# Two layers: linear attention with experts, windowed attention with routed token block

A Trainium2 kernel in Tile, and a series of changes to it. Each change is traced through the code, then its result is given.

The first layer normalises 16 blocks of 128 tokens, sums keys times values in four PSUM tiles, and then handles blocks of 512 tokens with linear attention, a shared expert and 16 routed experts. The second layer ranks tokens by `score`, gathers the best 256 through one-hot matmuls into `xs`, and runs a small transformer block on them. It then computes windowed attention for all tokens and adds the block's `delta` back through one-hot matmuls in `output`. Matmuls and transposes run on the Tensor engine, elementwise work is shared by Vector, Scalar and GpSimd, and sync and Scalar queues load and store. Tiles live in pools opened and closed per phase, and semaphores generated from each tile's writers and readers order the engines.

## The inputs

The reference program's inputs, by name, type and shape:

~~~text
L0_attn_hidden_states: float32 [1, 2048, 512]
L0_attn_q_w: float32 [512, 512]
L0_attn_q_b: float32 [512]
L0_attn_k_w: float32 [512, 512]
L0_attn_k_b: float32 [512]
L0_attn_v_w: float32 [512, 512]
L0_attn_v_b: float32 [512]
L0_attn_o_w: float32 [512, 512]
L0_attn_o_b: float32 [512]
L0_ffn_sw1: float32 [256, 512]
L0_ffn_swg: float32 [256, 512]
L0_ffn_sw2: float32 [512, 256]
L0_ffn_rw1: float32 [16, 256, 128]
L0_ffn_rwg: float32 [16, 256, 128]
L0_ffn_rw2: float32 [16, 128, 256]
L0_ffn_Wg: float32 [16, 512]
L0_ffn_Wdown: float32 [128, 512]
L0_ffn_Wup: float32 [512, 128]
L0_ffn_biases: float32 [16]
L1_attn_w_qkv: float32 [512, 1536]
L1_attn_w_out: float32 [512, 512]
L1_attn_q_gamma: float32 [32]
L1_attn_k_gamma: float32 [32]
L1_ffn_w_router: float32 [512]
L1_ffn_wq: float32 [512, 2048]
L1_ffn_bq: float32 [2048]
L1_ffn_wk: float32 [512, 1024]
L1_ffn_bk: float32 [1024]
L1_ffn_wv: float32 [512, 1024]
L1_ffn_bv: float32 [1024]
L1_ffn_wo: float32 [2048, 512]
L1_ffn_w_gate: float32 [512, 2048]
L1_ffn_w_up: float32 [512, 2048]
L1_ffn_w_down: float32 [2048, 512]
L1_ffn_ln1_w: float32 [512]
L1_ffn_ln2_w: float32 [512]
~~~

## The kernel

This version passes the check below.

~~~python
import math
from contextlib import ExitStack
import numpy as np
import concourse.bass as bass
import concourse.tile as tile
from concourse import mybir
from concourse._compat import with_exitstack
from concourse.masks import make_block_diagonal, make_identity
F32 = mybir.dt.float32
AF = mybir.ActivationFunctionType
ALU = mybir.AluOpType
AX = mybir.AxisListType
PSUM = bass.MemoryType.PSUM
P = 128
T = 2048
NT = T // P
D = 512
NC = D // P
HEADS, HD = 16, 32
TB = 512
NTB = T // TB
E, TOPK, LAT, HID = 16, 8, 128, 256
WIN = 1024
NWB = WIN // P + 1
K2 = T // 8
NH2, NKV2, HD2 = 16, 8, 128
INTER = 2048
NEG = -1e30
LOW = -3e38
@with_exitstack
def two_layer_kernel(ctx: ExitStack, tc: tile.TileContext, a: dict, out: bass.AP):
    nc = tc.nc
    V, S, G, PE = nc.vector, nc.scalar, nc.gpsimd, nc.tensor
    cpool = ctx.enter_context(tc.tile_pool(name="consts", bufs=1))
    keep = ctx.enter_context(tc.tile_pool(name="keep", bufs=1))
    def const(shape, name, pool=cpool):
        return pool.tile(shape, F32, tag=name, name=name)
    ident = const([P, P], "ident")
    make_identity(nc, ident)
    eps5 = const([P, 1], "eps5")
    G.memset(eps5, 1e-5)
    eps6 = const([P, 1], "eps6")
    G.memset(eps6, 1e-6)
    x = const([P, NT, D], "x", keep)
    mv2 = const([P, NT, 2], "mv2", keep)
    rstd2 = const([P, NT], "rstd2", keep)
    def load(eng, dst, src):
        eng.dma_start(out=dst, in_=src)
    def layernorm_stats(pool, dst, src, name):
        st = pool.tile([P, 6], F32, tag="bnst", name=name)
        V.bn_stats(out=st, in_=src)
        V.bn_aggr(out=dst, in_=st)
    def rsqrt_into(dst, var, eps, scale=1.0):
        S.activation(dst, var, AF.Sqrt, bias=eps, scale=scale)
        V.reciprocal(dst, dst)
    def transpose4(pool, src_of, dst, name, copy):
        tp = pool.tile([P, NC, P], F32, tag="tr", name=name)
        for c in range(NC):
            PE.transpose(tp[:, c, :], src_of(c), ident)
        copy(dst, tp)
    def vcopy(o, i):
        V.tensor_copy(o, i)
    def scopy(o, i):
        S.copy(o, i)
    with ExitStack() as l0:
        w0 = l0.enter_context(tc.tile_pool(name="w0", bufs=1))
        def weight(name, shape, src, eng, pool=w0):
            t = const(shape, name, pool)
            load(eng, t, src)
            return t
        xnT = const([P, NC, T], "xnT", w0)
        w_all = const([P, NT, E], "w_all", w0)
        bd = const([P, NC, P], "bd", w0)
        bdz = const([P, NC, P], "bdz", w0)
        with ExitStack() as p1:
            w1 = p1.enter_context(tc.tile_pool(name="w1", bufs=1))
            wk1 = p1.enter_context(tc.tile_pool(name="wk1", bufs=2))
            ps_kv = p1.enter_context(tc.tile_pool(name="ps_kv", bufs=1, space=PSUM))
            ps1 = p1.enter_context(tc.tile_pool(name="ps1", bufs=2, space=PSUM))
            for t in range(NT):
                load(nc.sync, x[:, t, :], a["x"][t * P : (t + 1) * P, :])
            kc = "(c p) o -> p c o"
            k_wT = weight("k_wT", [P, NC, D], a["k_wT"].rearrange(kc, p=P), S, w1)
            v_wT = weight("v_wT", [P, NC, D], a["v_wT"].rearrange(kc, p=P), S, w1)
            WgT = weight("WgT", [P, NC, E], a["WgT"].rearrange(kc, p=P), S)
            kb = weight("kb", [P, D], a["k_b"].partition_broadcast(P), S, w1)
            vb = weight("vb", [P, D], a["v_b"].partition_broadcast(P), S, w1)
            ob = weight("ob", [P, D], a["o_b"].partition_broadcast(P), S, w1)
            rb = weight("rb", [P, E], a["rbias"].partition_broadcast(P), S)
            q_b = weight("q_b", [P, NC], a["q_b"], S)
            q_wT = weight("q_wT", [P, NC, D], a["q_wT"].rearrange(kc, p=P), nc.sync)
            WdT = weight("WdT", [P, NC, LAT], a["WdT"].rearrange(kc, p=P), nc.sync)
            sw1T = weight("sw1T", [P, NC, HID], a["sw1T"].rearrange(kc, p=P), nc.sync)
            swgT = weight("swgT", [P, NC, HID], a["swgT"].rearrange(kc, p=P), nc.sync)
            rw1T = weight("rw1T", [P, E, HID], a["rw1T"], nc.sync)
            rwgT = weight("rwgT", [P, E, HID], a["rwgT"], nc.sync)
            rw2T = weight(
                "rw2T", [P, 2, E, LAT], a["rw2T"].rearrange("(b p) e l -> p b e l", p=P), nc.sync
            )
            o_wT = weight("o_wT", [P, NC, D], a["o_wT"].rearrange(kc, p=P), nc.sync)
            sw2T = weight("sw2T", [P, 2, D], a["sw2T"].rearrange(kc, p=P), nc.sync)
            WuT = weight("WuT", [P, D], a["WuT"], nc.sync)
            bmask = const([P, P], "bmask", w1)
            make_block_diagonal(nc, bmask, HD)
            mv = const([P, NT, 2], "mv", w1)
            rstd = const([P, NT], "rstd", w1)
            logits = const([P, NT, E], "logits", w1)
            for t in range(NT):
                layernorm_stats(wk1, mv[:, t, :], x[:, t, :], f"st_{t}")
                if t % 4 == 3:
                    rsqrt_into(rstd[:, t - 3 : t + 1], mv[:, t - 3 : t + 1, 1], eps5)
            kv = [ps_kv.tile([P, P + 1], F32, tag=f"kv{g}", name=f"kv{g}") for g in range(NC)]
            for t in range(NT):
                tok = slice(t * P, (t + 1) * P)
                xn = wk1.tile([P, D], F32, tag="xn", name=f"xn_{t}")
                V.tensor_scalar(
                    xn, x[:, t, :], mv[:, t, 0:1], rstd[:, t : t + 1], ALU.subtract, ALU.mult
                )
                G.tensor_tensor(x[:, t, :], x[:, t, :], ob, ALU.add)
                transpose4(
                    ps1, lambda c: xn[:, c * P : (c + 1) * P], xnT[:, :, tok], f"tr_{t}", scopy
                )
                pk = ps1.tile([P, D], F32, tag="mm", name=f"pk_{t}")
                for c in range(NC):
                    PE.matmul(pk, xnT[:, c, tok], k_wT[:, c, :], start=c == 0, stop=c == NC - 1)
                kk = wk1.tile([P, D], F32, tag="kk", name=f"kk_{t}")
                V.tensor_tensor(kk, pk, kb, ALU.add)
                pv = ps1.tile([P, D], F32, tag="mm", name=f"pv_{t}")
                for c in range(NC):
                    PE.matmul(pv, xnT[:, c, tok], v_wT[:, c, :], start=c == 0, stop=c == NC - 1)
                vv = wk1.tile([P, NC, P + 1], F32, tag="vv", name=f"vv_{t}")
                G.memset(vv[:, :, P : P + 1], 1.0)
                V.tensor_tensor(
                    vv[:, :, 0:P],
                    pv.rearrange("p (g e) -> p g e", g=NC),
                    vb.rearrange("p (g e) -> p g e", g=NC),
                    ALU.add,
                )
                ke = wk1.tile([P, D], F32, tag="ke", name=f"ke_{t}")
                V.tensor_scalar_min(ke, kk, 0.0)
                S.activation(ke, ke, AF.Exp)
                V.scalar_tensor_tensor(kk, kk, 0.0, ke, ALU.max, ALU.add)
                for g in range(NC):
                    PE.matmul(
                        kv[g], kk[:, g * P : (g + 1) * P], vv[:, g, :],
                        start=t == 0, stop=t == NT - 1,
                    )
                pg = ps1.tile([P, E], F32, tag="tr", name=f"pg_{t}")
                for c in range(NC):
                    PE.matmul(pg, xnT[:, c, tok], WgT[:, c, :], start=c == 0, stop=c == NC - 1)
                vcopy(logits[:, t, :], pg)
            for g in range(NC):
                V.tensor_tensor(bd[:, g, :], kv[g][:, 0:P], bmask, ALU.mult)
                ks = wk1.tile([P, 1], F32, tag="ks", name=f"ks_{g}")
                vcopy(ks, kv[g][:, P : P + 1])
                V.tensor_scalar_mul(bdz[:, g, :], bmask, ks)
            tie = const([P, E, E], "tie", w1)
            G.memset(tie, 1.0)
            G.affine_select(
                out=tie, in_=tie, pattern=[[1, E], [-1, E]], compare_op=ALU.is_gt, fill=0.0,
                base=0, channel_multiplier=0,
            )
            prob = const([P, NT, E], "prob", w1)
            S.activation(prob, logits, AF.Sigmoid)
            sc = const([P, NT, E], "sc", w1)
            V.tensor_tensor(sc, prob, rb.unsqueeze(1).to_broadcast([P, NT, E]), ALU.add)
            rank = const([P, NT, E], "rank", w1)
            for t in range(NT):
                other = sc[:, t, :].unsqueeze(1).to_broadcast([P, E, E])
                own = sc[:, t, :].unsqueeze(2).to_broadcast([P, E, E])
                gt = wk1.tile([P, E, E], F32, tag="gt", name=f"gt_{t}")
                eq = wk1.tile([P, E, E], F32, tag="eq", name=f"eq_{t}")
                V.tensor_tensor(gt, other, own, ALU.is_gt)
                V.tensor_tensor(eq, other, own, ALU.is_equal)
                V.tensor_tensor(eq, eq, tie, ALU.mult)
                V.tensor_tensor(gt, gt, eq, ALU.add)
                V.tensor_reduce(rank[:, t, :], gt, AX.X, ALU.add)
            V.scalar_tensor_tensor(prob, rank, TOPK - 0.5, prob, ALU.is_lt, ALU.mult)
            psm = const([P, NT], "psm", w1)
            V.tensor_reduce(psm, prob, AX.X, ALU.add)
            V.reciprocal(psm, psm)
            V.scalar_tensor_tensor(
                w_all, prob, 2.5, psm.unsqueeze(2).to_broadcast([P, NT, E]), ALU.mult, ALU.mult
            )
        with ExitStack() as p3:
            wk = p3.enter_context(tc.tile_pool(name="wk3", bufs=2))
            ps_acc = p3.enter_context(tc.tile_pool(name="ps_acc", bufs=1, space=PSUM))
            ps_w = p3.enter_context(tc.tile_pool(name="ps_w", bufs=1, space=PSUM))
            ps = p3.enter_context(tc.tile_pool(name="ps3", bufs=6, space=PSUM))
            def mm(name):
                return ps.tile([P, TB], F32, tag="mm", name=name)
            def glu(pa, pg, dst, name):
                r = wk.tile([P, TB], F32, tag="r", name=f"r_{name}")
                S.activation(r, pg, AF.Relu)
                S.activation(r, r, AF.Square)
                V.tensor_tensor(dst, pa, r, ALU.mult)
            for b in range(NTB):
                cols = slice(b * TB, (b + 1) * TB)
                atT = wk.tile([P, NC, TB], F32, tag="atT", name=f"atT_{b}", bufs=1)
                for g in range(NC):
                    pq = mm(f"pq_{b}_{g}")
                    for c in range(NC):
                        PE.matmul(
                            pq, q_wT[:, c, g * P : (g + 1) * P], xnT[:, c, cols],
                            start=c == 0, stop=c == NC - 1,
                        )
                    qe = wk.tile([P, TB], F32, tag="qe", name=f"qe_{b}_{g}")
                    V.tensor_scalar(qe, pq, q_b[:, g : g + 1], 0.0, ALU.add, ALU.min)
                    qr = wk.tile([P, TB], F32, tag="qr", name=f"qr_{b}_{g}")
                    S.activation(qr, pq, AF.Relu, bias=q_b[:, g : g + 1])
                    S.activation(qe, qe, AF.Exp)
                    V.tensor_tensor(qe, qe, qr, ALU.add)
                    pz = mm(f"pz_{b}_{g}")
                    PE.matmul(pz, bdz[:, g, :], qe, start=True, stop=True)
                    pn = mm(f"pn_{b}_{g}")
                    PE.matmul(pn, bd[:, g, :], qe, start=True, stop=True)
                    V.tensor_scalar_add(qr, pz, 1e-6)
                    V.reciprocal(qr, qr)
                    V.tensor_tensor(atT[:, g, :], pn, qr, ALU.mult)
                pl = mm(f"pl_{b}")
                for c in range(NC):
                    PE.matmul(pl, WdT[:, c, :], xnT[:, c, cols], start=c == 0, stop=c == NC - 1)
                xl = wk.tile([P, TB], F32, tag="xl", name=f"xl_{b}")
                scopy(xl, pl)
                sh = wk.tile([P, 2, TB], F32, tag="sh", name=f"sh_{b}", bufs=1)
                for j in range(2):
                    hb = slice(j * P, (j + 1) * P)
                    pa, pg = mm(f"sa_{b}_{j}"), mm(f"sg_{b}_{j}")
                    for wT, pp in ((swgT, pg), (sw1T, pa)):
                        for c in range(NC):
                            PE.matmul(
                                pp, wT[:, c, hb], xnT[:, c, cols], start=c == 0, stop=c == NC - 1
                            )
                    glu(pa, pg, sh[:, j, :], f"s{b}_{j}")
                acc = ps_acc.tile([P, TB], F32, tag="acc", name=f"acc_{b}")
                for e in range(E):
                    pw = ps_w.tile([P, TB], F32, tag="pw", name=f"pw_{b}_{e}")
                    for i in range(TB // P):
                        t = b * (TB // P) + i
                        PE.transpose(
                            pw[:, i * P : (i + 1) * P],
                            w_all[:, t, e : e + 1].to_broadcast([P, P]),
                            ident,
                        )
                    xw = wk.tile([P, TB], F32, tag="xw", name=f"xw_{b}_{e}")
                    V.tensor_tensor(xw, pw, xl, ALU.mult)
                    for j in range(2):
                        hb = slice(j * P, (j + 1) * P)
                        pg = mm(f"eg_{b}_{e}_{j}")
                        PE.matmul(pg, rwgT[:, e, hb], xl, start=True, stop=True)
                        pa = mm(f"ea_{b}_{e}_{j}")
                        PE.matmul(pa, rw1T[:, e, hb], xw, start=True, stop=True)
                        h = wk.tile([P, TB], F32, tag="h", name=f"h_{b}_{e}_{j}", bufs=3)
                        glu(pa, pg, h, f"e{b}_{e}_{j}")
                        PE.matmul(
                            acc, rw2T[:, j, e, :], h,
                            start=e == 0 and j == 0, stop=e == E - 1 and j == 1,
                        )
                accT = wk.tile([P, TB], F32, tag="accT", name=f"accT_{b}")
                scopy(accT, acc)
                for i in range(TB // P):
                    t = b * (TB // P) + i
                    tok = slice(i * P, (i + 1) * P)
                    po = mm(f"po_{b}_{i}")
                    for g in range(NC):
                        PE.matmul(po, atT[:, g, tok], o_wT[:, g, :], start=g == 0, stop=False)
                    for j in range(2):
                        PE.matmul(po, sh[:, j, tok], sw2T[:, j, :], start=False, stop=False)
                    PE.matmul(po, accT[:, tok], WuT, start=False, stop=True)
                    V.tensor_tensor(x[:, t, :], po, x[:, t, :], ALU.add)
                    layernorm_stats(wk, mv2[:, t, :], x[:, t, :], f"st2_{t}")
    l1 = ctx.enter_context(tc.tile_pool(name="l1", bufs=1))
    mask = const([P, NWB, P], "mask", l1)
    G.memset(mask, 0.0)
    G.affine_select(
        out=mask[:, 0, :], in_=mask[:, 0, :], pattern=[[1, P]], compare_op=ALU.is_ge, fill=NEG,
        base=0, channel_multiplier=-1,
    )
    G.affine_select(
        out=mask[:, NWB - 1, :], in_=mask[:, NWB - 1, :], pattern=[[-1, P]],
        compare_op=ALU.is_ge, fill=NEG, base=0, channel_multiplier=1,
    )
    score = const([P, NT], "score", l1)
    delta = const([P, 2, D], "delta", l1)
    posrow = const([P, T], "posrow", l1)
    slot = const([P, 2], "slot", l1)
    G.iota(slot, pattern=[[P, 2]], base=0, channel_multiplier=1,
           allow_small_or_imprecise_dtypes=True)
    wqp = ExitStack()
    wq_pool = wqp.enter_context(tc.tile_pool(name="wqp", bufs=1, side="right"))
    w_qkv = const([P, NC, 3 * D], "w_qkv", wq_pool)
    for j in range(3):
        load(
            S, w_qkv[:, :, j * D : (j + 1) * D],
            a["w_qkv"][:, j * D : (j + 1) * D].rearrange("(c p) o -> p c o", p=P),
        )
    rsqrt_into(rstd2, mv2[:, :, 1], eps5)
    with ExitStack() as p5:
        f5 = p5.enter_context(tc.tile_pool(name="f5", bufs=1))
        fw = p5.enter_context(tc.tile_pool(name="fw", bufs=4))
        def stream(src, name):
            t = fw.tile([P, NC, D], F32, tag="fw", name=name)
            load(nc.sync, t, src.rearrange("(c p) o -> p c o", p=P))
            return t
        xs = const([P, 2, D], "xs", f5)
        rope2 = const([P, 2, P], "rope2", f5)
        gate = const([P, 2], "gate", f5)
        lnw = const([P, 2, NC], "lnw", f5)
        load(S, lnw[:, 0, :], a["ln1_w"])
        load(S, lnw[:, 1, :], a["ln2_w"])
        with ExitStack() as p5a:
            r5 = p5a.enter_context(tc.tile_pool(name="r5", bufs=1))
            wk = p5a.enter_context(tc.tile_pool(name="wk5", bufs=2))
            ps = p5a.enter_context(tc.tile_pool(name="ps5", bufs=2, space=PSUM))
            ps_g = p5a.enter_context(tc.tile_pool(name="ps_g", bufs=1, space=PSUM))
            AUXW = P + 3
            aux = const([P, NT, AUXW], "aux", r5)
            load(S, aux[:, :, 0:P], a["rope2"].rearrange("(t p) d -> p t d", p=P))
            vcopy(aux[:, :, P + 1], mv2[:, :, 0])
            vcopy(aux[:, :, P + 2], rstd2)
            before = const([P, P], "before", r5)
            G.memset(before, 1.0)
            G.affine_select(
                out=before, in_=before, pattern=[[-1, P]], compare_op=ALU.is_gt, fill=0.0,
                base=0, channel_multiplier=1,
            )
            after = const([P, P], "after", r5)
            G.memset(after, 1.0)
            G.affine_select(
                out=after, in_=after, pattern=[[1, P]], compare_op=ALU.is_gt, fill=0.0,
                base=0, channel_multiplier=-1,
            )
            ones = const([P, P], "ones", r5)
            G.memset(ones, 1.0)
            places = const([P, K2], "places", r5)
            G.iota(places, pattern=[[1, K2]], base=0, channel_multiplier=0,
                   allow_small_or_imprecise_dtypes=True)
            def to_rows(dst, cols, name):
                for q in range(NT // 4):
                    tp = ps.tile([P, 4 * P], F32, tag="row", name=f"{name}_{q}")
                    for i in range(4):
                        t = 4 * q + i
                        PE.transpose(
                            tp[:, i * P : (i + 1) * P],
                            cols[:, t : t + 1].to_broadcast([P, P]), ident,
                        )
                    scopy(dst[:, q * 4 * P : (q + 1) * 4 * P], tp)
            wr = const([P, D], "wr", r5)
            load(S, wr, a["w_router"].partition_broadcast(P))
            for t in range(NT):
                xn = wk.tile([P, D], F32, tag="xn", name=f"xnr_{t}")
                V.tensor_scalar(
                    xn, x[:, t, :], mv2[:, t, 0:1], rstd2[:, t : t + 1], ALU.subtract, ALU.mult
                )
                V.scalar_tensor_tensor(
                    xn, xn, 1.0, wr, ALU.mult, ALU.mult, accum_out=score[:, t : t + 1]
                )
            vcopy(aux[:, :, P], score)
            srow = const([P, T], "srow", r5)
            to_rows(srow, score, "srow")
            cnt = const([P, NT, 3], "cnt", r5)
            G.memset(cnt, 0.0)
            for t in range(NT):
                own = score[:, t : t + 1]
                j1 = wk.tile([P, T], F32, tag="j1", name=f"j1_{t}", bufs=1)
                if t > 0:
                    V.tensor_scalar(
                        j1[:, 0 : t * P], srow[:, 0 : t * P], own, None, ALU.is_ge, ALU.add,
                        accum_out=cnt[:, t, 0:1],
                    )
                if t < NT - 1:
                    V.tensor_scalar(
                        j1[:, (t + 1) * P : T], srow[:, (t + 1) * P : T], own, None, ALU.is_gt,
                        ALU.add, accum_out=cnt[:, t, 1:2],
                    )
                mine = srow[:, t * P : (t + 1) * P]
                j2 = j1[:, t * P : (t + 1) * P]
                V.scalar_tensor_tensor(j2, mine, own, before, ALU.is_equal, ALU.mult)
                V.scalar_tensor_tensor(
                    j2, mine, own, j2, ALU.is_gt, ALU.add, accum_out=cnt[:, t, 2:3]
                )
            sel = const([P, NT], "sel", r5)
            V.tensor_reduce(sel, cnt, AX.X, ALU.add)
            V.tensor_scalar(sel, sel, K2 - 0.5, None, ALU.is_lt)
            inc = const([P, NT], "inc", r5)
            V.tensor_tensor_scan(inc, ones[:, 0:NT], sel, 0.0, ALU.mult, ALU.add)
            V.tensor_tensor(inc, inc, sel, ALU.subtract)
            pp = ps.tile([P, NT], F32, tag="row", name="pplace")
            PE.matmul(pp, after, sel, start=True, stop=False)
            PE.matmul(pp, ones, inc, start=False, stop=True)
            pos = const([P, NT], "pos", r5)
            V.scalar_tensor_tensor(pos, pp, 1.0, sel, ALU.add, ALU.mult)
            V.tensor_scalar_add(pos, pos, -1.0)
            to_rows(posrow, pos, "prow")
            gx = [ps_g.tile([P, D], F32, tag=f"gx{j}", name=f"gx{j}") for j in range(2)]
            ga = [ps_g.tile([P, AUXW], F32, tag=f"ga{j}", name=f"ga{j}") for j in range(2)]
            for t in range(NT):
                hot = wk.tile([P, K2], F32, tag="hot", name=f"hot_{t}")
                V.tensor_scalar(hot, places, pos[:, t : t + 1], None, ALU.is_equal)
                for j in range(2):
                    w = hot[:, j * P : (j + 1) * P]
                    PE.matmul(gx[j], w, x[:, t, :], start=t == 0, stop=t == NT - 1)
                    PE.matmul(ga[j], w, aux[:, t, :], start=t == 0, stop=t == NT - 1)
            for j in range(2):
                st = wk.tile([P, 3], F32, tag="st", name=f"gst_{j}")
                vcopy(st, ga[j][:, P : P + 3])
                vcopy(rope2[:, j, :], ga[j][:, 0:P])
                S.activation(gate[:, j : j + 1], st[:, 0:1], AF.Sigmoid)
                V.tensor_scalar(
                    xs[:, j, :], gx[j], st[:, 1:2], st[:, 2:3], ALU.subtract, ALU.mult
                )
        wk = p5.enter_context(tc.tile_pool(name="wk6", bufs=2))
        ps_a = p5.enter_context(tc.tile_pool(name="ps_a6", bufs=1, space=PSUM))
        ps = p5.enter_context(tc.tile_pool(name="ps6", bufs=4, space=PSUM))
        ps_t = p5.enter_context(tc.tile_pool(name="ps_t6", bufs=2, space=PSUM))
        def rms_norm_T(src, which, name):
            hT = wk.tile([P, NC, K2], F32, tag="hT", name=f"hT_{name}", bufs=1)
            for j in range(2):
                ss = wk.tile([P, 1], F32, tag="ss", name=f"ss_{name}_{j}")
                h = wk.tile([P, D], F32, tag="hn", name=f"hn_{name}_{j}")
                S.activation(h, src[:, j, :], AF.Square, accum_out=ss)
                rsqrt_into(ss, ss, eps6, 1.0 / D)
                V.tensor_scalar_mul(h, src[:, j, :], ss)
                tp = ps_t.tile([P, NC, P], F32, tag="tr", name=f"trh_{name}_{j}")
                for c in range(NC):
                    PE.transpose(tp[:, c, :], h[:, c * P : (c + 1) * P], ident)
                V.tensor_tensor(
                    hT[:, :, j * P : (j + 1) * P], tp,
                    lnw[:, which].unsqueeze(2).to_broadcast([P, NC, P]), ALU.mult,
                )
            return hT
        def project(hT, wt, j, bias, dst, name):
            pj = ps.tile([P, D], F32, tag="mm", name=name)
            for c in range(NC):
                PE.matmul(
                    pj, hT[:, c, j * P : (j + 1) * P], wt[:, c, :], start=c == 0, stop=c == NC - 1
                )
            V.tensor_tensor(dst, pj, bias, ALU.add)
        hT = rms_norm_T(xs, 0, "a")
        NHC = D // HD2
        q2T = const([P, NH2, K2], "q2T", f5)
        k2T = const([P, NKV2, K2], "k2T", f5)
        v2 = const([P, 2, NKV2 * HD2], "v2", f5)
        HH2 = HD2 // 2
        def rope_project(w_in, b_in, n_heads, dstT, name):
            for ch in range(n_heads // NHC):
                cs = slice(ch * D, (ch + 1) * D)
                wt = stream(w_in[:, cs], f"{name}w_{ch}")
                bt = wk.tile([P, D], F32, tag="bt", name=f"{name}b_{ch}")
                load(S, bt, b_in[cs].partition_broadcast(P))
                for j in range(2):
                    qv = wk.tile([P, NHC, HD2], F32, tag="qv", name=f"{name}v_{ch}_{j}")
                    project(
                        hT, wt, j, bt, qv.rearrange("p h d -> p (h d)"), f"{name}p_{ch}_{j}"
                    )
                    cos = rope2[:, j, 0:HH2].unsqueeze(1)
                    sin = rope2[:, j, HH2:P].unsqueeze(1)
                    r1 = wk.tile([P, NHC, HD2], F32, tag="r1", name=f"{name}r1_{ch}_{j}")
                    r2 = wk.tile([P, NHC, HD2], F32, tag="r2", name=f"{name}r2_{ch}_{j}")
                    half = [P, NHC, HH2]
                    lo, hi = slice(0, HH2), slice(HH2, HD2)
                    for s in (lo, hi):
                        V.tensor_tensor(
                            r1[:, :, s], qv[:, :, s], cos.to_broadcast(half), ALU.mult
                        )
                    V.tensor_tensor(r2[:, :, lo], qv[:, :, hi], sin.to_broadcast(half), ALU.mult)
                    V.tensor_tensor(r2[:, :, hi], qv[:, :, lo], sin.to_broadcast(half), ALU.mult)
                    V.tensor_tensor(r1[:, :, lo], r1[:, :, lo], r2[:, :, lo], ALU.subtract)
                    V.tensor_tensor(r1[:, :, hi], r1[:, :, hi], r2[:, :, hi], ALU.add)
                    transpose4(
                        ps_t, lambda c: r1[:, c, :],
                        dstT[:, ch * NHC : (ch + 1) * NHC, j * P : (j + 1) * P],
                        f"{name}t_{ch}_{j}", scopy,
                    )
        rope_project(a["wk"], a["bk"], NKV2, k2T, "k2")
        for ch in range(NKV2 * HD2 // D):
            cs = slice(ch * D, (ch + 1) * D)
            wt = stream(a["wv"][:, cs], f"v2w_{ch}")
            bt = wk.tile([P, D], F32, tag="bt", name=f"v2b_{ch}")
            load(S, bt, a["bv"][cs].partition_broadcast(P))
            for j in range(2):
                project(hT, wt, j, bt, v2[:, j, cs], f"v2p_{ch}_{j}")
        rope_project(a["wq"], a["bq"], NH2, q2T, "q2")
        oT = const([P, NH2, K2], "oT", f5)
        for h in range(NH2):
            kvh = h // (NH2 // NKV2)
            for j in range(2):
                n = (j + 1) * P
                pS = ps.tile([P, K2], F32, tag="mm", name=f"s2_{h}_{j}")
                PE.matmul(
                    pS[:, :n], q2T[:, h, j * P : (j + 1) * P], k2T[:, kvh, 0:n],
                    start=True, stop=True,
                )
                pr = wk.tile([P, K2], F32, tag="pr", name=f"pr_{h}_{j}")
                mx = wk.tile([P, 3], F32, tag="mx", name=f"mx_{h}_{j}")
                V.tensor_tensor_reduce(
                    pr[:, :n], pS[:, :n],
                    mask[:, NWB - 1 - j : NWB, :].rearrange("p b k -> p (b k)"),
                    1.0 / math.sqrt(HD2), LOW, ALU.add, ALU.max, mx[:, 0:1],
                )
                V.tensor_scalar_mul(mx[:, 1:2], mx[:, 0:1], -1.0)
                S.activation(
                    pr[:, :n], pr[:, :n], AF.Exp, bias=mx[:, 1:2], accum_out=mx[:, 2:3]
                )
                V.reciprocal(mx[:, 0:1], mx[:, 2:3])
                V.tensor_scalar_mul(pr[:, :n], pr[:, :n], mx[:, 0:1])
                tp = ps_t.tile([P, 2, P], F32, tag="tr", name=f"trp_{h}_{j}")
                for b in range(j + 1):
                    PE.transpose(tp[:, b, :], pr[:, b * P : (b + 1) * P], ident)
                pT = wk.tile([P, 2, P], F32, tag="pT", name=f"pT_{h}_{j}")
                scopy(pT[:, : j + 1, :], tp[:, : j + 1, :])
                po = ps.tile([P, P], F32, tag="mm", name=f"o2_{h}_{j}")
                for b in range(j + 1):
                    PE.matmul(
                        po, v2[:, b, kvh * HD2 : (kvh + 1) * HD2], pT[:, b, :],
                        start=b == 0, stop=b == j,
                    )
                vcopy(oT[:, h, j * P : (j + 1) * P], po)
        ao = const([P, 2, D], "ao", f5)
        pa = [ps_a.tile([P, D], F32, tag=f"acc{j}", name=f"pao_{j}") for j in range(2)]
        for ch in range(NH2 // NC):
            wt = stream(a["wo"][ch * D : (ch + 1) * D, :], f"wo_{ch}")
            for i in range(NC):
                h = ch * NC + i
                for j in range(2):
                    PE.matmul(
                        pa[j], oT[:, h, j * P : (j + 1) * P], wt[:, i, :],
                        start=h == 0, stop=h == NH2 - 1,
                    )
        for j in range(2):
            scopy(ao[:, j, :], pa[j])
            V.tensor_tensor(xs[:, j, :], xs[:, j, :], ao[:, j, :], ALU.add)
        hT = rms_norm_T(xs, 1, "b")
        pm = [ps_a.tile([P, D], F32, tag=f"acc{j}", name=f"pm_{j}") for j in range(2)]
        NFC = INTER // D
        for ch in range(NFC):
            cs = slice(ch * D, (ch + 1) * D)
            wg = stream(a["w_gate"][:, cs], f"wg_{ch}")
            wu = stream(a["w_up"][:, cs], f"wu_{ch}")
            wd = stream(a["w_down"][cs, :], f"wd_{ch}")
            for i in range(NC):
                fs = slice(i * P, (i + 1) * P)
                pg = ps.tile([P, K2], F32, tag="mm", name=f"mg_{ch}_{i}")
                for c in range(NC):
                    PE.matmul(pg, wg[:, c, fs], hT[:, c, :], start=c == 0, stop=c == NC - 1)
                pu = ps.tile([P, K2], F32, tag="mm", name=f"mu_{ch}_{i}")
                for c in range(NC):
                    PE.matmul(pu, wu[:, c, fs], hT[:, c, :], start=c == 0, stop=c == NC - 1)
                sg = wk.tile([P, K2], F32, tag="sg", name=f"sg_{ch}_{i}")
                S.activation(sg, pg, AF.Silu)
                V.tensor_tensor(sg, pu, sg, ALU.mult)
                for j in range(2):
                    PE.matmul(
                        pm[j], sg[:, j * P : (j + 1) * P], wd[:, i, :],
                        start=ch == 0 and i == 0, stop=ch == NFC - 1 and i == NC - 1,
                    )
        for j in range(2):
            V.tensor_tensor(delta[:, j, :], pm[j], ao[:, j, :], ALU.add)
            V.tensor_scalar_mul(delta[:, j, :], delta[:, j, :], gate[:, j : j + 1])
    qkv = ctx.enter_context(tc.tile_pool(name="qkv", bufs=1))
    qT = const([P, NC, T], "qT", qkv)
    kT = const([P, NC, T], "kT", qkv)
    v = const([P, NT, D], "v", qkv)
    with ExitStack() as p4:
        w4 = p4.enter_context(tc.tile_pool(name="w4", bufs=1))
        wk = p4.enter_context(tc.tile_pool(name="wk4", bufs=2))
        ps_t = p4.enter_context(tc.tile_pool(name="ps_t4", bufs=2, space=PSUM))
        ps = p4.enter_context(tc.tile_pool(name="ps4", bufs=2, space=PSUM))
        cosg = const([P, NT, 2, HD], "cosg", w4)
        sing = const([P, NT, 2, HD], "sing", w4)
        gam = const([P, 2, 2, HD], "gam", w4)
        HH = HD // 2
        for j, n in enumerate(("q_gamma", "k_gamma")):
            load(S, cosg[:, :, j, :], a["cos1"].rearrange("(t p) d -> p t d", p=P))
            load(S, sing[:, :, j, :], a["sin1"].rearrange("(t p) d -> p t d", p=P))
            load(S, gam[:, 0, j, :], a[n].partition_broadcast(P))
            load(S, gam[:, 1, j, 0:HH], a[n][HH:HD].partition_broadcast(P))
            load(S, gam[:, 1, j, HH:HD], a[n][0:HH].partition_broadcast(P))
        for j, tab in enumerate((cosg, sing)):
            V.tensor_tensor(
                tab, tab, gam[:, j].unsqueeze(1).to_broadcast([P, NT, 2, HD]), ALU.mult
            )
        for t in range(NT):
            tok = slice(t * P, (t + 1) * P)
            xn = wk.tile([P, D], F32, tag="xn", name=f"xn2_{t}")
            V.tensor_scalar(
                xn, x[:, t, :], mv2[:, t, 0:1], rstd2[:, t : t + 1], ALU.subtract, ALU.mult
            )
            xnt = wk.tile([P, NC, P], F32, tag="xnt", name=f"xnt_{t}")
            transpose4(ps_t, lambda c: xn[:, c * P : (c + 1) * P], xnt, f"tr2_{t}", scopy)
            pp = []
            for j in range(3):
                pj = ps.tile([P, D], F32, tag=f"p{j}", name=f"p{j}_{t}")
                for c in range(NC):
                    PE.matmul(
                        pj, xnt[:, c, :], w_qkv[:, c, j * D : (j + 1) * D],
                        start=c == 0, stop=c == NC - 1,
                    )
                pp.append(pj)
            scopy(v[:, t, :], pp[2])
            qk = wk.tile([P, 2, HEADS, HD], F32, tag="qk", name=f"qk_{t}")
            t1 = wk.tile([P, 2, HEADS, HD], F32, tag="t1", name=f"t1_{t}", bufs=1)
            rr = wk.tile([P, 2, HEADS], F32, tag="rr", name=f"rr_{t}")
            for j in range(2):
                S.activation(t1[:, j].rearrange("p h d -> p (h d)"), pp[j], AF.Square)
            V.tensor_reduce(rr, t1, AX.X, ALU.add)
            rsqrt_into(rr, rr, eps6, 1.0 / HD)
            for j in range(2):
                V.tensor_tensor(
                    qk[:, j], pp[j].rearrange("p (h d) -> p h d", d=HD),
                    rr[:, j].unsqueeze(2).to_broadcast([P, HEADS, HD]), ALU.mult,
                )
            V.tensor_tensor(
                t1, qk, cosg[:, t].unsqueeze(2).to_broadcast([P, 2, HEADS, HD]), ALU.mult
            )
            t2 = wk.tile([P, 2, HEADS, HD], F32, tag="t2", name=f"t2_{t}", bufs=1)
            for lo, src in ((0, HH), (HH, 0)):
                V.tensor_tensor(
                    t2[:, :, :, lo : lo + HH], qk[:, :, :, src : src + HH],
                    sing[:, t, :, lo : lo + HH].unsqueeze(2).to_broadcast([P, 2, HEADS, HH]),
                    ALU.mult,
                )
            V.tensor_tensor(qk, t1, t2, ALU.add)
            for j, (dst, cp) in enumerate(((qT, scopy), (kT, vcopy))):
                transpose4(
                    ps_t,
                    lambda g: qk[:, j, 4 * g : 4 * g + 4, :].rearrange("p h d -> p (h d)"),
                    dst[:, :, tok], f"trqk_{t}_{j}", cp,
                )
    wqp.close()
    wo_pool = ctx.enter_context(tc.tile_pool(name="wo_pool", bufs=1))
    w_out = const([P, NC, D], "w_out", wo_pool)
    load(S, w_out, a["w_out"].rearrange("(c p) o -> p c o", p=P))
    sp = ctx.enter_context(tc.tile_pool(name="sp", bufs=6))
    pt = ctx.enter_context(tc.tile_pool(name="pt", bufs=4))
    wk = ctx.enter_context(tc.tile_pool(name="wk7", bufs=2))
    ps_s = ctx.enter_context(tc.tile_pool(name="ps_s", bufs=4, space=PSUM))
    ps_t = ctx.enter_context(tc.tile_pool(name="ps_t7", bufs=2, space=PSUM))
    ps_o = ctx.enter_context(tc.tile_pool(name="ps_o7", bufs=1, space=PSUM))
    isq = 1.0 / math.sqrt(HD)
    def blocks(i):
        nb = min(i + 1, NWB)
        return nb, i + 1 - nb
    def probabilities(i, g):
        nb, kb0 = blocks(i)
        nch = -(-nb // 4)
        ss = [sp.tile([P, NWB * P], F32, tag="s", name=f"s_{i}_{g}_{h}") for h in range(4)]
        mx = wk.tile([P, nch, 4], F32, tag="mx", name=f"mx_{i}_{g}")
        lo = 0
        for c in range(nch):
            w = nb // nch + (c < nb % nch)
            ks = slice((kb0 + lo) * P, (kb0 + lo + w) * P)
            ms = mask[:, NWB - nb + lo : NWB - nb + lo + w, :].rearrange("p b k -> p (b k)")
            pS = []
            for h in range(4):
                r = slice(h * HD, (h + 1) * HD)
                pc = ps_s.tile([P, 4 * P], F32, tag="s", name=f"ps_{i}_{g}_{c}_{h}")
                PE.matmul(
                    pc[:, : w * P], qT[r, g, i * P : (i + 1) * P], kT[r, g, ks],
                    start=True, stop=True,
                )
                pS.append(pc)
            for h in range(4):
                V.tensor_tensor_reduce(
                    ss[h][:, lo * P : (lo + w) * P], pS[h][:, : w * P], ms, isq,
                    LOW if c == 0 else mx[:, c - 1, h : h + 1],
                    ALU.add, ALU.max, mx[:, c, h : h + 1],
                )
            lo += w
        nm = wk.tile([P, 4], F32, tag="nm", name=f"nm_{i}_{g}")
        V.tensor_scalar_mul(nm, mx[:, nch - 1, :], -1.0)
        rs = wk.tile([P, 4], F32, tag="rs", name=f"rs_{i}_{g}")
        for h in range(4):
            S.activation(
                ss[h][:, : nb * P], ss[h][:, : nb * P], AF.Exp, bias=nm[:, h : h + 1],
                accum_out=rs[:, h : h + 1],
            )
        V.reciprocal(rs, rs)
        return ss, rs
    def values(i, g, ss, rs, aT):
        nb, kb0 = blocks(i)
        pts = []
        for h in range(4):
            pth = pt.tile([P, NWB, P], F32, tag="pt", name=f"pt_{i}_{g}_{h}")
            for n, b0 in enumerate(range(0, nb, 4)):
                w = min(4, nb - b0)
                tp = ps_t.tile([P, 4, P], F32, tag="tr", name=f"tp_{i}_{g}_{h}_{n}")
                for b in range(w):
                    PE.transpose(tp[:, b, :], ss[h][:, (b0 + b) * P : (b0 + b + 1) * P], ident)
                (vcopy if n == 1 else scopy)(pth[:, b0 : b0 + w, :], tp[:, :w, :])
            pts.append(pth)
        pr = ps_t.tile([P, P], F32, tag="tr", name=f"pr_{i}_{g}")
        rx = wk.tile([P, 4, HD], F32, tag="rx", name=f"rx_{i}_{g}")
        vcopy(rx, rs.unsqueeze(2).to_broadcast([P, 4, HD]))
        PE.transpose(pr, rx.rearrange("p h d -> p (h d)"), ident)
        rb = wk.tile([P, P], F32, tag="rb", name=f"rb_{i}_{g}")
        scopy(rb, pr)
        po = ps_o.tile([P, P], F32, tag="av", name=f"av_{i}_{g}")
        for b in range(nb):
            for h in range(4):
                hs = slice((4 * g + h) * HD, (4 * g + h + 1) * HD)
                PE.matmul(
                    po[h * HD : (h + 1) * HD, :], v[:, kb0 + b, hs], pts[h][:, b, :],
                    start=b == 0, stop=b == nb - 1,
                )
        V.tensor_tensor(aT[:, g, :], po, rb, ALU.mult)
    def output(i, aT):
        po = ps_o.tile([P, D], F32, tag="out", name=f"po_{i}")
        for g in range(NC):
            PE.matmul(po, aT[:, g, :], w_out[:, g, :], start=g == 0, stop=False)
        for j in range(2):
            hot = wk.tile([P, P], F32, tag="hot", name=f"hotT_{i}_{j}")
            V.tensor_scalar(
                hot, posrow[:, i * P : (i + 1) * P], slot[:, j : j + 1], None, ALU.is_equal
            )
            PE.matmul(po, hot, delta[:, j, :], start=False, stop=j == 1)
        o = wk.tile([P, D], F32, tag="o", name=f"o_{i}", bufs=1)
        V.tensor_scalar(
            o, x[:, i, :], mv2[:, i, 0:1], rstd2[:, i : i + 1], ALU.subtract, ALU.mult
        )
        G.tensor_tensor(o, o, x[:, i, :], ALU.add)
        V.tensor_tensor(o, po, o, ALU.add)
        load(nc.sync, out[i * P : (i + 1) * P, :], o)
    aTs = {}
    def finish(i, g, ss, rs):
        values(i, g, ss, rs, aTs[i])
        if g == NC - 1:
            output(i, aTs.pop(i))
    pending = None
    for i in range(NT):
        aTs[i] = wk.tile([P, NC, P], F32, tag="aT", name=f"aT_{i}")
        for g in range(NC):
            got = (i, g, *probabilities(i, g))
            if pending is not None:
                finish(*pending)
            pending = got
    finish(*pending)
def _rope(n, dim):
    inv = (np.float32(1.0) / np.float32(10000.0) ** (np.arange(0, dim, 2, dtype=np.float32) / np.float32(dim))).astype(np.float32)
    ang = np.arange(n, dtype=np.float32)[:, None] * inv[None, :]
    return np.cos(ang).astype(np.float32), np.sin(ang).astype(np.float32)
def _layouts(inputs):
    g = {k: np.asarray(w) for k, w in inputs.items()}
    a0, f0, a1, f1 = "L0_attn_", "L0_ffn_", "L1_attn_", "L1_ffn_"
    d = {"x": g[a0 + "hidden_states"].reshape(T, D)}
    for n in "qkvo":
        d[n + "_wT"] = g[f"{a0}{n}_w"].T
        d[n + "_b"] = g[f"{a0}{n}_b"]
    d["q_b"] = d["q_b"].reshape(NC, P).T
    d["sw1T"], d["swgT"], d["sw2T"] = (g[f0 + n].T for n in ("sw1", "swg", "sw2"))
    d["rw1T"], d["rwgT"], d["rw2T"] = (g[f0 + n].transpose(2, 0, 1) for n in ("rw1", "rwg", "rw2"))
    d["WgT"], d["WdT"], d["WuT"] = (g[f0 + n].T for n in ("Wg", "Wdown", "Wup"))
    d["rbias"] = g[f0 + "biases"]
    for n in ("w_qkv", "w_out", "q_gamma", "k_gamma"):
        d[n] = g[a1 + n]
    for n in ("w_router", "wq", "bq", "wk", "bk", "wv", "bv", "wo", "w_gate", "w_up", "w_down"):
        d[n] = g[f1 + n]
    for n in ("ln1_w", "ln2_w"):
        d[n] = g[f1 + n].reshape(NC, P).T
    cos, sin = _rope(T, HD)
    d["cos1"] = np.concatenate([cos, cos], 1)
    d["sin1"] = np.concatenate([-sin, sin], 1)
    d["rope2"] = np.concatenate(_rope(T, HD2), 1)
    return {k: np.ascontiguousarray(w) for k, w in d.items()}
def kernel(**inputs):
    import concourse.bacc as bacc
    from concourse.bass_utils import run_bass_kernel_spmd
    nc = bacc.Bacc("TRN2", target_bir_lowering=False, num_devices=1)
    arrays, aps = {}, {}
    for name, w in _layouts(inputs).items():
        arrays[f"in_{name}"] = w
        aps[name] = nc.dram_tensor(
            f"in_{name}", w.shape, mybir.dt.from_np(w.dtype), kind="ExternalInput"
        ).ap()
    out = nc.dram_tensor("out_0", (T, D), F32, kind="ExternalOutput").ap()
    with tile.TileContext(nc) as tc:
        two_layer_kernel(tc, aps, out)
    r = run_bass_kernel_spmd(nc, [arrays], core_ids=[0])
    return r.results[0]["out_0"].reshape(1, T, D)
~~~

## The check

Each version is built for the chip and then run in the instruction-level simulator with its race detector on. The run must end, and the outputs must be finite and agree with the reference within bounds. A version can fail by a data race (a PSUM bank conflict among them), a semaphore race, a deadlock, NaN or inf, wrong values, a read of memory that it has not written, or a refusal by the build. The simulator fills memory that was never written with NaN and refuses most reads of bytes that still belong to an earlier tile. Tile gives a tile its slot at its first write; tiles of one tag take their slots in the order in which the code first writes them, while other ready work may be reordered; a deadlock over slots is found when the kernel is built.

## Change 1, to the kernel above

~~~diff
--- before.py
+++ after.py
@@ -286,8 +286,8 @@
     slot = const([P, 2], "slot", l1)
     G.iota(slot, pattern=[[P, 2]], base=0, channel_multiplier=1,
            allow_small_or_imprecise_dtypes=True)
-    wqp = ExitStack()
-    wq_pool = wqp.enter_context(tc.tile_pool(name="wqp", bufs=1, side="right"))
+    wqp = tc.tile_pool(name="wqp", bufs=1, side="right")
+    wq_pool = wqp.__enter__()
     w_qkv = const([P, NC, 3 * D], "w_qkv", wq_pool)
     for j in range(3):
         load(
@@ -627,7 +627,7 @@
                     lambda g: qk[:, j, 4 * g : 4 * g + 4, :].rearrange("p h d -> p (h d)"),
                     dst[:, :, tok], f"trqk_{t}_{j}", cp,
                 )
-    wqp.close()
+    wqp.__exit__(None, None, None)
     wo_pool = ctx.enter_context(tc.tile_pool(name="wo_pool", bufs=1))
     w_out = const([P, NC, D], "w_out", wo_pool)
     load(S, w_out, a["w_out"].rearrange("(c p) o -> p c o", p=P))
@@ -722,19 +722,19 @@
         V.tensor_tensor(o, po, o, ALU.add)
         load(nc.sync, out[i * P : (i + 1) * P, :], o)
     aTs = {}
-    def finish(i, g, ss, rs):
-        values(i, g, ss, rs, aTs[i])
-        if g == NC - 1:
-            output(i, aTs.pop(i))
     pending = None
     for i in range(NT):
         aTs[i] = wk.tile([P, NC, P], F32, tag="aT", name=f"aT_{i}")
         for g in range(NC):
             got = (i, g, *probabilities(i, g))
-            if pending is not None:
-                finish(*pending)
+            for p in (pending,):
+                if p is not None:
+                    values(*p, aTs[p[0]])
+                    if p[1] == NC - 1:
+                        output(p[0], aTs[p[0]])
             pending = got
-    finish(*pending)
+    values(*pending, aTs[pending[0]])
+    output(NT - 1, aTs[NT - 1])
 def _rope(n, dim):
     inv = (np.float32(1.0) / np.float32(10000.0) ** (np.arange(0, dim, 2, dtype=np.float32) / np.float32(dim))).astype(np.float32)
     ang = np.arange(n, dtype=np.float32)[:, None] * inv[None, :]
~~~

This change enters and exits the `wqp` pool by hand in place of an ExitStack, and inlines `finish` into the loop without popping `aTs`. Two things are to be checked: whether the two `aT` slots rotate although `aTs` keeps every tile, and whether `w_qkv` is released only after its last reader and before `pt` and `wk7` need the space.

`wk` is pool `wk7` with `bufs=2`, so tag `aT` has two slots. `aT_i` is first written by `V.tensor_tensor(aT[:, g, :], po, rb, ALU.mult)` with `g` = 0 and last read by the four matmuls on `aT[:, g, :]` in `output`. `for p in (pending,):` runs once per `g`, so `output` for `i` precedes `values` for `(i + 1, 0)`. Fifteen such calls and `output(NT - 1, aTs[NT - 1])` make 16. A tile's release depends on the instructions that access it, so a reference kept in `aTs` holds no slot, and `aT_2` takes over from `aT_0` after those matmuls.

The last reader of `w_qkv` is `PE.matmul(pj, ...)` at `t` = 15, `j` = 2. `wqp.__exit__(None, None, None)` stands after that loop and before `wo_pool`, and reused bytes wait for the released tile's readers. With the 24 KiB returned, the final pools take 207.6 KiB: consts and `keep` 32.75, `l1` 16.6, `qkv` 96, `w_out` 8, `sp` 27, `pt` 18, `wk7` 9.25. That is within the usable 208 KiB and is what the kernel above takes, so both places hold.

Verdict: it passes the check.

Result: the version passed the check.

## Change 2, to the kernel above

~~~diff
--- before.py
+++ after.py
@@ -270,6 +270,11 @@
                     V.tensor_tensor(x[:, t, :], po, x[:, t, :], ALU.add)
                     layernorm_stats(wk, mv2[:, t, :], x[:, t, :], f"st2_{t}")
     l1 = ctx.enter_context(tc.tile_pool(name="l1", bufs=1))
+    qT = const([P, NC, T], "qT", l1)
+    kT = const([P, NC, T], "kT", l1)
+    v = const([P, NT, D], "v", l1)
+    w_out = const([P, NC, D], "w_out", l1)
+    load(S, w_out, a["w_out"].rearrange("(c p) o -> p c o", p=P))
     mask = const([P, NWB, P], "mask", l1)
     G.memset(mask, 0.0)
     G.affine_select(
~~~

This change creates `qT`, `kT`, `v` and `w_out` in `l1` and loads that `w_out`, while the later allocations under the same names remain. Two things are to be checked: whether `probabilities`, `values` and `output` use the later, written tiles, and whether SBUF has room for what the `l1` tiles occupy through the `p5`, `p4` and final phases.

`qT`, `kT` and `v` are bound again by the `const` calls on `qkv` before `p4` writes them, and `w_out` is bound again by the call on `wo_pool`, followed by its own `load`. `probabilities`, `values` and `output` look the names up when called, after all four rebindings. They read the later, written tiles, so the first place holds.

The `l1` tiles cost 32,768 bytes per partition for each of `qT`, `kT` and `v`, and 8,192 for `w_out`: 106,496 in all. A pool is sized by the tags created in it, whether or not a tile is used afterwards, and `l1` stays open to the end of the kernel. `l1` becomes 16,992 + 106,496 = 123,488. When `f5` opens, the consts and `keep` pools hold 33,536 and `w_qkv` 24,576, together 181,600 with `l1`. That leaves about 31,200 of the usable 208 KiB (about 212,800 bytes). `f5` needs 58,432, of which `q2T` and `oT` alone are 32,768. The later `p4` and final phases would overflow as well, but `f5` is the first pool without room, and the build refuses it.

Verdict: the build refuses it.

Result: the version was refused by the build.

~~~text
ValueError: Not enough space for pool "f5" with 57.0625 kb per partition, max_allocated=0 in MemoryType.SB. There was 30.5 kb per partition left
  Pool allocated at kernel.py:304
  line 782, in kernel: two_layer_kernel(tc, aps, out)
~~~

## Change 3, on top of change 1

~~~diff
--- before.py
+++ after.py
@@ -714,7 +714,7 @@
                 hot, posrow[:, i * P : (i + 1) * P], slot[:, j : j + 1], None, ALU.is_equal
             )
             PE.matmul(po, hot, delta[:, j, :], start=False, stop=j == 1)
-        o = wk.tile([P, D], F32, tag="o", name=f"o_{i}", bufs=1)
+        o = wk.tile([P, D], F32, tag="o", name=f"o_{i}")
         V.tensor_scalar(
             o, x[:, i, :], mv2[:, i, 0:1], rstd2[:, i : i + 1], ALU.subtract, ALU.mult
         )
@@ -722,6 +722,10 @@
         V.tensor_tensor(o, po, o, ALU.add)
         load(nc.sync, out[i * P : (i + 1) * P, :], o)
     aTs = {}
+    def finish(i, g, ss, rs):
+        values(i, g, ss, rs, aTs[i])
+        if g == NC - 1:
+            output(i, aTs.pop(i))
     pending = None
     for i in range(NT):
         aTs[i] = wk.tile([P, NC, P], F32, tag="aT", name=f"aT_{i}")
~~~

This change drops `bufs=1` from the output tile `o`, giving it the two slots of `wk7`, and defines a `finish` function that nothing calls. Two things are to be checked: whether each slot of `o` is rewritten only after its store to `out` has finished, and whether the second `o` fits in SBUF beside `qkv`, `wo_pool`, `sp`, `pt` and the rest of `wk7`.

`o` is written by `V.tensor_scalar`, `G.tensor_tensor` and `V.tensor_tensor`, then read by the store `load(nc.sync, out[i * P : (i + 1) * P, :], o)`. The release of `o_i` depends on all of these, the store's completion included. With two slots the first write of `o_{i+2}` waits for that release, so the first place holds. `finish` is only defined and adds no instruction.

Each slot of `o` is 512 × 4 = 2,048 bytes per partition. One slot of every tag in `wk7` is 64 for `mx`, 32 each for `nm` and `rs`, 512 each for `rx`, `rb` and `hot`, and 2,048 each for `aT` and `o`: 5,760. With two slots throughout, the pool needs 11,520. Already open are the consts and `keep` pools with 33,536, `l1` 16,992, `qkv` 98,304, `wo_pool` 8,192, `sp` 6 × 4,608 = 27,648 and `pt` 4 × 4,608 = 18,432, together 203,104. About 208 KiB, 212,992 bytes, are usable, which leaves at most 9,888. `wk7` is at least 1,632 bytes too large, and the build refuses it.

Verdict: the build refuses it.

Result: the version was refused by the build.

~~~text
ValueError: Not enough space for pool "wk7" with 11.25 kb per partition, max_allocated=0 in MemoryType.SB. There was 9.5 kb per partition left
  Pool allocated at kernel.py:636
  line 781, in kernel: two_layer_kernel(tc, aps, out)
~~~
